# A change to a kernel

A Trainium2 kernel in raw Bass. Each change is traced through the code before it is run; then its result is given, and at the end why.

## The inputs

From the reference program:

~~~python
kernel_name = 'mk_xattn_ffn_d2_seqx_r8_6b820c'
~~~

The reference program's inputs, by name, type and shape:

~~~text
x: float32 [8, 128, 128]
ctx_1024: float32 [8, 128, 128]
mask_BxS2_bk0: bool [8, 128]
L0_xattn_ln_x_w: float32 [128]
L0_xattn_ln_x_b: float32 [128]
L0_xattn_ln_l_w: float32 [128]
L0_xattn_ln_l_b: float32 [128]
L0_xattn_Wq: float32 [128, 512]
L0_xattn_Wkv: float32 [128, 1024]
L0_xattn_q_scale: float32 [64]
L0_xattn_k_scale: float32 [64]
L0_xattn_Wo: float32 [512, 128]
L0_xattn_ln_o_w: float32 [128]
L0_xattn_ln_o_b: float32 [128]
L0_ffn_qweights: int32 [6, 128, 128]
L0_ffn_scales: float32 [6, 128, 8]
L0_ffn_biases: float32 [6, 128]
L0_ffn_lora_a: float32 [6, 32, 128]
L0_ffn_lora_b: float32 [6, 128, 32]
L0_ffn_ln_gamma: float32 [3, 128]
L0_ffn_ln_beta: float32 [3, 128]
L1_xattn_W_qa: float32 [8, 128, 128]
L1_xattn_b_qa: float32 [8, 128]
L1_xattn_W_ka: float32 [8, 128, 128]
L1_xattn_b_ka: float32 [8, 128]
L1_xattn_W_va: float32 [8, 128, 128]
L1_xattn_b_va: float32 [8, 128]
L1_xattn_W_qt: float32 [8, 128, 128]
L1_xattn_b_qt: float32 [8, 128]
L1_xattn_W_kt: float32 [8, 128, 128]
L1_xattn_b_kt: float32 [8, 128]
L1_xattn_W_vt: float32 [8, 128, 128]
L1_xattn_b_vt: float32 [8, 128]
L1_xattn_W_o: float32 [8, 128, 128]
L1_xattn_b_o: float32 [8, 128]
L1_xattn_W_ffn: float32 [8, 128, 128]
L1_xattn_b_ffn: float32 [8, 128]
L1_xattn_gamma: float32 [8, 128]
L1_xattn_beta: float32 [8, 128]
L1_xattn_gating_factor: float32 [8]
L1_ffn_w_gate: float32 [352, 128]
L1_ffn_w_up: float32 [352, 128]
L1_ffn_w_down: float32 [128, 352]
~~~

## The kernel

This version passes the check below. Parts that the changes do not touch are left out, as marked.

~~~python
import math
from contextlib import ExitStack
import numpy as np
import concourse.bass as bass
from concourse import mybir
from concourse.alu_op_type import AluOpType as ALU
F32, F32R, BF16 = mybir.dt.float32, mybir.dt.float32r, mybir.dt.bfloat16
ACT = mybir.ActivationFunctionType
AX = mybir.AxisListType
P = 128
B = 8
D = 128
H = 8
DH0 = 64
DH1 = D // H
# ... lines 16 to 40 left out
def build(nc, x, ctx, mask, wq, wkv, wo, qweights, qscales, lora_a, lora_b, vecs, ropebias, w1, gating,
          w_gate, w_up, w_down, consts, out):
    es = ExitStack()
    with es:
# ... lines 45 to 56 left out
        ident = cst[:, C_ID:C_ID + P]
# ... lines 58 to 62 left out
        x_rows = sb("x_rows", [P, B, D])
        c_rows = sb("c_rows", [P, B, D])
        wq_s = sb("wq_s", [P, H * DH0])
        wkv_s = sb("wkv_s", [P, 2 * H * DH0])
        wo_s = sb("wo_s", [P, PAIRS, D])
# ... lines 68 to 73 left out
        bc = sb("bc", [P, 10, P])
        BC_B1, BC_LNOW, BC_LNOB, BC_BVA, BC_BO, BC_BFFN = 0, 3, 4, 5, 7, 8
# ... lines 76 to 85 left out
        cn = sb("cn", [P, 2, D])
        xl = sb("xl", [P, 2, D])
# ... lines 88 to 109 left out
        y_rows = sb("y_rows", [P, B, D])
        qw_i = qkn[0][:, :, :].rearrange("p a b -> p (a b)")[:, 0:NLIN * D].bitcast(mybir.dt.int32)\
            .rearrange("p (l d) -> p l d", l=NLIN)
        qw_s = sb("qw_s", [P, NLIN, D // GROUP])
# ... lines 114 to 116 left out
        lbT = sb("lbT", [RANK, NLIN, D])
        wffn = sb("wffn", [P, NLIN, D])
        w1_s = qkn[1][:, :, :].rearrange("p a b -> p (a b)")[:, 0:8 * D].rearrange("p (m d) -> p m d", m=8)
        w1T = sb("w1T", [P, 8, D])
        w1rot = sb("w1rot", [P, 4, D])
        gate = sb("gate", [P, 1])
        NWG = 6 * D + FF
# ... lines 124 to 126 left out
        wdT = sb("wdT", [P, 3, D])
# ... lines 128 to 130 left out
        hT = big1[:, 0:1024]
# ... lines 132 to 137 left out
        rows_n = big1[:, 6144:7168].rearrange("p (b d) -> p b d", b=B)
# ... lines 139 to 160 left out
        R = [pb(f"ring{i}", 512) for i in range(2)]
        S = [pb(f"scores{c}", 1024) for c in range(2)]
        O = [pb(f"outs{i}", 512) for i in range(2)]
        banks = [R[0][:, :], R[1][:, :], S[0][:, 0:512], S[0][:, 512:1024], S[1][:, 0:512],
                 S[1][:, 512:1024], O[0][:, :], O[1][:, :]]
        ld = {n: sem(f"ld_{n}") for n in ("cst", "ctx", "x", "vec", "bc", "mask", "wkv", "wq", "wo", "ffn",
                                          "lora", "w1", "fp4")}
        stored = sem("stored")
        vchain = sem("vchain")
# ... lines 170 to 224 left out
        rows_ready = sem("rows_ready")
# ... lines 226 to 233 left out
        hrows_ps = sem("hrows_ps")
        x2_ready = sem("x2_ready")
# ... lines 236 to 240 left out
        rope_sum = sem("rope_sum")
# ... lines 242 to 267 left out
        def _(sp):
# ... lines 269 to 274 left out
            sp.dma_start(x_rows[:, :, :], x_src).then_inc(ld["x"], 16)
# ... lines 276 to 289 left out
            for t in range(B):
                sp.wait_ge(out_rdy, t + 1)
                sp.dma_start(out[t, :, :], x_rows[:, t, :]).then_inc(stored, 16)
            sp.wait_ge(stored, 16 * B)
        @block.gpsimd
        def _(pool):
# ... lines 296 to 312 left out
            def scale_qk(t, par):
                pool.wait_ge(A.xposed, count(t - 2, 2, 3))
                nc.gpsimd.tensor_tensor(
                    qkn[par][:, :, :].rearrange("p k (h d) -> p (k h) d", d=DH0),
                    raw[:, t, :, :].rearrange("p k (h d) -> p (k h) d", d=DH0),
                    rn[:, t, :].unsqueeze(2).broadcast_to([P, 3 * H, DH0]), ALU.mult).then_inc(A.input_ready, 1)
# ... lines 319 to 326 left out
            pool.wait_ge(ld["bc"], 64)
            nc.gpsimd.tensor_tensor(x_rows[:, :, :], x_rows[:, :, :],
                                    bc[:, BC_LNOB, :].unsqueeze(1).broadcast_to([P, B, P]), ALU.add)\
# ... lines 330 to 348 left out
            nc.gpsimd.memset(w4[FF - 2 * P:P, 0:6 * D].rearrange("p (k c i) -> p k c i", k=2, c=3)[:, :, 2, :], 0.0)\
# ... lines 350 to 372 left out
            def stage_q(t, par, k):
                pool.wait_ge(C.shifted, count(t - 2, 1, 2))
                kind = 2 * k + 1
                nc.gpsimd.tensor_tensor(
                    qblk[par][kind].rearrange("p (h n) -> p h n", h=H),
                    q_hl[:, kind, bass.ds(t * P, P)].unsqueeze(1).broadcast_to([P, H, P]),
                    headmask.unsqueeze(2).broadcast_to([P, H, P]), ALU.mult).then_inc(q_lower, 1)
# ... lines 380 to 393 left out
            pool.wait_ge(rows_ready, 2)
            nc.gpsimd.tensor_tensor(x3b, rows_n, bc[:, BC_BO, :].unsqueeze(1).broadcast_to([P, B, P]), ALU.add)\
# ... lines 396 to 420 left out
        def _(act):
# ... lines 422 to 426 left out
            for k, (row, n) in enumerate(((R_BIAS, 1), (R_BIAS + 2, 1), (R_BIAS + 4, 1), (R_LNOW, 6))):
                act.dma_start(bc[:, k:k + n, :], vecs[row:row + n, :].partition_broadcast(P)).then_inc(ld["bc"], 16)
# ... lines 429 to 436 left out
            def save_v(t, half):
                act.wait_ge(projected, count(t, (1, 4)[half], 5))
                nc.scalar.activation(
                    v0[:, t, half, 0:H * V0].rearrange("p (h n) -> p h n", n=V0)[:, :, 0:DH0],
                    banks[(3, 6)[half]].rearrange("p (h d) -> p h d", d=DH0), ACT.Copy).then_inc(v_saved, 1)
# ... lines 442 to 458 left out
            nc.scalar.activation(w1T[:, QA:KT, :], banks[2][:, 0:3 * D], ACT.Copy)
            nc.scalar.activation(w1T[:, KT, :], banks[2][:, 3 * D:4 * D], ACT.Copy, scale=gate[:, :])
            nc.scalar.activation(w1T[:, VA:WF + 1, :], banks[3], ACT.Copy).then_inc(prep_a, 1)
            act.wait_ge(prep_ps, 3)
            nc.scalar.activation(lbT[:, 0:4, :], banks[6][0:RANK, :], ACT.Copy)
            nc.scalar.activation(lbT[:, 4:6, :], banks[7][0:RANK, 0:2 * D], ACT.Copy).then_inc(prep_a, 1)
# ... lines 465 to 472 left out
            def hi_k(t, par, half):
                act.wait_ge(A.xposed, count(t, 1 + half, 3))
                act.wait_ge(A.shifted, count(t - 2, 1, 2))
                nc.scalar.activation(kT_hi[par][:, :, half * P:(half + 1) * P],
                                     R[1 - half][:, :].rearrange("p (k n) -> p k n", n=P), ACT.Copy,
                                     scale=kscol[:, :]).then_inc(A.hi_ready, 1)
            def hi_q(t, par):
                act.wait_ge(A.xposed, count(t, 0, 3))
                for e in range(2):
                    rows = slice(64 * e, 64 * e + 64)
                    last = nc.scalar.activation(qz_hi[par][rows, :, e, :],
                                                R[0][rows, :].rearrange("p (k n) -> p k n", n=P), ACT.Copy)
# ... lines 485 to 489 left out
            def outT(a, t, cols):
                act.wait_ge(a.oT_ps, count(t))
                act.wait_ge(a.y_ps, count(t - 1))
                nc.scalar.activation(oT[:, 0:cols // P, :], R[1][:, 0:cols], ACT.Copy).then_inc(a.oT_ready, 1)
            def save_y(t):
                act.wait_ge(A.y_ps, count(t))
                nc.scalar.activation(y_rows[:, t, :], R[1][:, 0:D], ACT.Copy).then_inc(A.y_ready, 1)
# ... lines 497 to 509 left out
            nc.scalar.activation(wffn[:, 0:4, :], banks[4], ACT.Copy)
            nc.scalar.activation(wffn[:, 4:6, :], banks[5][:, 0:2 * D], ACT.Copy).then_inc(prep_a, 1)
# ... lines 512 to 515 left out
            with act.Fori(0, B // 2 - 1) as i:
                attend0(2 * i + 1, 1, True, True)
                attend0(2 * i + 2, 0, True, True)
            attend0(B - 1, 1, True, False)
            outT(A, B - 1, 512)
            save_y(B - 1)
            def hidden_transposed(g):
                for t in (2 * g, 2 * g + 1):
                    act.wait_ge(hqT_ps, t + 1)
                    if t >= 2:
                        act.wait_ge(dn_ps, t - 1)
                    nc.scalar.activation(hqT[t % 2][:, 0:2 * P], R[t % 2][:, 0:2 * P], ACT.Copy)
                    nc.scalar.activation(hqT[t % 2][0:CW[2], 2 * P:3 * P], R[t % 2][0:CW[2], 2 * P:3 * P],
                                         ACT.Copy).then_inc(hqT_rdy, 1)
            def rows_transposed(n, dst, scale=1.0, bias=0.0):
                act.wait_ge(rowsT_ps, n)
                for g in range(2):
                    last = nc.scalar.activation(dst[:, g * 512:(g + 1) * 512], R[g][:, :], ACT.Identity, bias=bias,
                                                scale=scale)
                last.then_inc(rowsT, 1)
            def upper(n):
                w, g = ROTATIONS[n]
                act.wait_ge(rope_sum, n + 1)
                src = rope_t[n // 4][2 * (n % 2)]
                if w in (KA, KT):
                    m = (KA, KT).index(w)
                    dst = k_hl[:, 4 * g:4 * g + 4, 2 * m, :]
                    nc.scalar.activation(dst.bitcast(F32R), src.rearrange("p (b n) -> p b n", n=P), ACT.Copy)
                    nc.scalar.activation(k_bf[:, m, g * 512:(g + 1) * 512], src, ACT.Copy).then_inc(rope_hi, 1)
                else:
                    nc.scalar.activation(q_hl[:, 2 * (QA, QT).index(w), g * 512:(g + 1) * 512].bitcast(F32R), src,
                                         ACT.Copy).then_inc(rope_hi, 1)
            act.wait_ge(ctxT_ps, 1)
            for g in range(2):
                last = nc.scalar.activation(ctxT[:, g * 512:(g + 1) * 512], banks[2 + g], ACT.Copy)
            last.then_inc(ctxT_rdy, 1)
            rows_transposed(1, hT)
            for blk in range(3):
                for g in range(2):
                    n = 2 * blk + g + 1
                    act.wait_ge(upT_ps, n)
                    nc.scalar.activation(gT[g], banks[4 + g], ACT.Gelu, bias=vcol[:, R_BETA + blk:R_BETA + blk + 1],
                                         scale=vcol[:, R_GAMMA + blk:R_GAMMA + blk + 1]).then_inc(gelu, 1)
                for g in range(2):
                    act.wait_ge(down_ps, 2 * blk + g + 1)
                    nc.scalar.activation(hT[:, g * 512:(g + 1) * 512], banks[6 + g], ACT.Identity,
# ... lines 562 to 567 stand in the diff
                upper(n)
            act.wait_ge(w4T_ps, 1)
            for k in range(2):
                for c, width in enumerate(CW):
                    nc.scalar.activation(wguT[:, k, c * P:c * P + width], banks[2 + k][:, c * P:c * P + width], ACT.Copy)
            for c, width in enumerate(CW):
                last = nc.scalar.activation(wdT[0:width, c, :], R[0][0:width, c * P:(c + 1) * P], ACT.Copy)
            last.then_inc(w4T_rdy, 1)
            def narrow_q(t, par, k):
                act.wait_ge(C.scored, count(t - 2, 3, 4))
                act.wait_ge(q_spread, count(t, k, 2))
                nc.scalar.activation(q_bf[par][:, k, :, :].rearrange("p h n -> p (h n)"),
                                     qblk[par][2 * k].bitcast(F32), ACT.Copy).then_inc(q_narrow, 1)
            def transposed_z(t, par):
                act.wait_ge(C.oT_ps, count(t + 1))
                act.wait_ge(zff_ps, count(t - 2))
                nc.scalar.activation(zT[par], R[1][:, P:2 * P], ACT.Identity, bias=vcol[:, R_B1:R_B1 + 1],
                                     scale=vcol[:, R_G1:R_G1 + 1]).then_inc(zT_ready, 1)
            def attend1(t, par, behind, more):
                if more >= 1:
                    narrow_q(t + 1, 1 - par, 1)
                exponentials(C, t, 0, 0.0)
                if behind >= 2:
                    transposed_z(t - 2, par)
                if behind >= 1:
                    outT(C, t - 1, P)
                exponentials(C, t, 1, 0.0)
                if more >= 2:
                    narrow_q(t + 2, par, 0)
            narrow_q(0, 0, 0)
            narrow_q(0, 0, 1)
            upper(6)
            narrow_q(1, 1, 0)
            upper(7)
            attend1(0, 0, 0, 2)
            attend1(1, 1, 1, 2)
            with act.Fori(1, B // 2 - 1) as i:
                attend1(2 * i, 0, 2, 2)
                attend1(2 * i + 1, 1, 2, 2)
            attend1(B - 2, 0, 2, 1)
            attend1(B - 1, 1, 2, 0)
            def rows_quantized(g):
                act.wait_ge(xqT_ps, g + 1)
                nc.scalar.activation(xqT[g], R[g][:, :], ACT.Copy).then_inc(xqT_rdy, 1)
            def silus(t):
                act.wait_ge(gu_ps, t + 1)
                nc.scalar.activation(sil[t % 2], banks[2 + 2 * (t % 2)][:, 0:FF], ACT.Silu).then_inc(silu, 1)
            rows_quantized(0)
# ... lines 616 to 634 left out
        def _(dve):
# ... lines 636 to 642 left out
            nc.vector.tensor_copy(ident_bf[:, :], ident)
# ... lines 644 to 646 left out
            nc.vector.tensor_scalar(mask_f[:, :], mask_u8[:, :], MASKED, -MASKED, ALU.mult, ALU.add)
            dve.wait_ge(zeroed, 1)
            nc.vector.tensor_scalar(maskrow[0:1, :, 0:P], maskr_u8[:, :].rearrange("o (b t) -> o b t", b=B),
                                    MASKED, -MASKED, ALU.mult, ALU.add)
# ... lines 651 to 669 left out
            nc.vector.tensor_scalar(vpe[:, 0:B], mv[:, 0:B, 1], EPS, None, ALU.add).then_inc(statd, 1)
            dve.wait_ge(prep_a, 1)
            link(nc.vector.tensor_scalar(gate[:, :], gate[:, :], 1.0, None, ALU.add))
            nc.vector.reciprocal(gate[:, :], gate[:, :]).then_inc(prep_v, 1)
            dve.wait_ge(ld["x"], 16)
            for t in range(B, 2 * B):
                last = nc.vector.bn_stats(stat[:, t, :], x_rows[:, t - B, :])
# ... lines 677 to 680 left out
            nc.vector.tensor_scalar(vpe[:, B:2 * B], mv[:, B:2 * B, 1], 1.0 + EPS, EPS * EPS, ALU.mult, ALU.add)\
                .then_inc(statd, 1)
            dve.wait_ge(ld["ffn"], 32)
            link(nc.vector.tensor_scalar(w_deq, qw_i, 1.0 / 7.5, -1.0, ALU.mult, ALU.add))
            nc.vector.tensor_tensor(w_deq.rearrange("p l (g c) -> p (l g) c", c=GROUP),
                                    w_deq.rearrange("p l (g c) -> p (l g) c", c=GROUP),
                                    qw_s[:, :, :].rearrange("p l g -> p (l g)").unsqueeze(2)
                                    .broadcast_to([P, NLIN * D // GROUP, GROUP]), ALU.mult).then_inc(prep_v, 1)
# ... lines 689 to 696 left out
            def normalize(t, par):
# ... lines 698 to 700 left out
                nc.vector.tensor_scalar(xl[:, par, :], x_rows[:, t, :], mv[:, t + B, 0:1], rstd[:, bass.ds(t + B, 1)],
                                        ALU.subtract, ALU.mult).then_inc(ln_ready, 1)
            def save_qk(t, k):
                dve.wait_ge(squared, count(t, k, 3))
                nc.vector.tensor_copy(raw[:, t, k, :], banks[(2, 4, 5)[k]]).then_inc(copied, 1)
                nc.vector.tensor_reduce(ssq[:, t, k * H:(k + 1) * H],
                                        sq[:, k * 512:(k + 1) * 512].rearrange("p (h d) -> p h d", d=DH0),
                                        axis=AX.X, op=ALU.add).then_inc(summed, 1)
# ... lines 709 to 743 left out
            def max_operand(a, t, par):
                dve.wait_ge(a.maxT, count(t))
                dve.wait_ge(a.shifted, count(t - 2, 1, 2))
                nc.vector.tensor_tensor(mblk[par][0:H, :, :],
                                        R[1][0:H, 0:P].unsqueeze(1).broadcast_to([H, 4, P]),
                                        cst[0:H, C_M4:C_M4 + 4].unsqueeze(2).broadcast_to([H, 4, P]),
                                        ALU.mult).then_inc(a.mblk_ready, 1)
            def divide(a, t, g, dh):
# ... lines 752 to 756 left out
                nc.vector.tensor_tensor(
                    o_rows[:, 4 * g * dh:4 * (g + 1) * dh].rearrange("p (h d) -> p h d", d=dh), heads[:, :, 0:dh],
                    rden[:, 4 * g:4 * g + 4].unsqueeze(2).broadcast_to([P, 4, dh]), ALU.mult).then_inc(a.divided, 1)
            def moments(src, at, tiles, eps_scale=1.0):
                for t in range(tiles):
                    last = nc.vector.bn_stats(stat[:, at + t, :], src[:, t, :])
                link(last)
                for t in range(tiles):
                    last = nc.vector.bn_aggr(mv[:, at + t, :], stat[:, at + t, :])
                link(last)
                nc.vector.tensor_scalar(vpe[:, at:at + tiles], mv[:, at:at + tiles, 1], EPS, None, ALU.add)\
                    .then_inc(statd, 1)
            def normalized(n, dst, src, at, tiles):
                dve.wait_ge(powed, n)
                for t in range(tiles):
                    last = nc.vector.tensor_scalar(dst[:, t, :], src[:, t, :], mv[:, at + t, 0:1],
                                                   rstd[:, at + t:at + t + 1], ALU.subtract, ALU.mult)
                return last
            def along(v, tiles=B):
                return v.unsqueeze(1).broadcast_to([P, tiles, P])
            def quantize_levels(src, n, between=None):
# ... lines 778 to 780 left out
                spread = lambda v: v[:, 0:blocks].unsqueeze(2).broadcast_to([P, blocks, GROUP])
# ... lines 782 to 791 left out
                link(nc.vector.tensor_tensor(sum_, ratio, step, ALU.add))
# ... lines 793 to 796 left out
            def levels_scaled(dst, levels, n):
                as_blocks = lambda v: v.rearrange("p (b c) -> p b c", c=GROUP)
                return nc.vector.tensor_tensor(
                    as_blocks(dst), as_blocks(levels),
                    sc4[:, 0:n // GROUP].unsqueeze(2).broadcast_to([P, n // GROUP, GROUP]), ALU.mult)
# ... lines 802 to 807 left out
            def y_variance(t, par):
                dve.wait_ge(y_moments, count(t, 1, 3))
                nc.vector.tensor_scalar(vpe[:, bass.ds(t, 1)], mv[:, par, 1:2], EPS, None, ALU.add).then_inc(y_moments, 1)
            def residual(t, par):
                nc.vector.scalar_tensor_tensor(out=y_rows[:, t, :], in0=y_rows[:, t, :], scalar=mv[:, par, 0:1],
                                               in1=bc[:, BC_LNOW, :], op0=ALU.subtract, op1=ALU.mult)\
# ... lines 814 to 816 left out
                nc.vector.scalar_tensor_tensor(out=x_rows[:, t, :], in0=y_rows[:, t, :],
                                               scalar=rstd[:, bass.ds(t, 1)], in1=x_rows[:, t, :], op0=ALU.mult,
                                               op1=ALU.add).then_inc(x_moments, 1)
            def x_sums(t, par):
                nc.vector.bn_stats(stat[:, 2 + par, :], x_rows[:, t, :]).then_inc(x_moments, 1)
            def x_mean(t, par):
                nc.vector.bn_aggr(mv[:, 2 + par, :], stat[:, 2 + par, :]).then_inc(x_moments, 1)
            def x_variance(t, par):
                dve.wait_ge(x_moments, count(t, 3, 5))
                nc.vector.tensor_scalar(vpe[:, bass.ds(t + B, 1)], mv[:, 2 + par, 1:2], EPS, None, ALU.add)\
                    .then_inc(x_moments, 1)
            def x_rows_normed(t, par):
                dve.wait_ge(x_powed, count(t))
                nc.vector.tensor_scalar(y_rows[:, t, :], x_rows[:, t, :], mv[:, 2 + par, 0:1], rstd[:, bass.ds(t + B, 1)],
# ... lines 831 to 869 left out
            dve.wait_ge(ld["bc"], 64)
# ... lines 871 to 905 left out
            for k in range(4):
                dve.wait_ge(v1_ps, k + 1)
                last = nc.vector.tensor_tensor(
                    v1[:, 2 * k:2 * k + 2, :, 0:H * V1].rearrange("p b c (h n) -> p (b c) h n", n=V1)[:, :, :, 0:DH1],
                    banks[4 + k].rearrange("p (c h d) -> p c h d", c=4, d=DH1),
                    bc[:, BC_BVA:BC_BVA + 2, :].rearrange("p c (h d) -> p c h d", d=DH1).unsqueeze(1)
                    .broadcast_to([P, 2, 2, H, DH1]), ALU.add)
                last.then_inc(v1_rdy, 1)
            as4 = lambda v: v.rearrange("p (b n) -> p b n", n=P)
            def rotation(n):
                w, g = ROTATIONS[n]
                cos, sin = (2, 3) if w in (KA, KT) else (0, 1)
                t0, t1 = rope_t[n // 4][2 * (n % 2)], rope_t[n // 4][2 * (n % 2) + 1]
                straight, turned = rope_banks(n)
                dve.wait_ge(rope_ps, n + 1)
                if n >= 2:
                    dve.wait_ge(rope_rdy, n - 1)
                nc.vector.scalar_tensor_tensor(out=as4(t0), in0=as4(banks[straight]),
                                               scalar=vcol[:, R_BQA + w:R_BQA + w + 1],
                                               in1=along(rope[:, cos, :], 4), op0=ALU.add, op1=ALU.mult)
                link(nc.vector.scalar_tensor_tensor(out=as4(t1), in0=as4(banks[turned]), scalar=rbcol[:, w:w + 1],
                                                    in1=along(rope[:, sin, :], 4), op0=ALU.add, op1=ALU.mult))
                nc.vector.tensor_tensor(t0, t0, t1, ALU.add).then_inc(rope_sum, 1)
            def rotation_parts(n):
                w, g = ROTATIONS[n]
                m = (KA, KT, QA, QT).index(w)
                t0 = rope_t[n // 4][2 * (n % 2)]
                dve.wait_ge(rope_hi, n + 1)
                if m < 2:
                    hi, lo = k_hl[:, 4 * g:4 * g + 4, 2 * m, :], k_hl[:, 4 * g:4 * g + 4, 2 * m + 1, :]
                    nc.vector.tensor_tensor(lo.bitcast(F32R), as4(t0), hi, ALU.subtract).then_inc(rope_rdy, 1)
                else:
                    hi = q_hl[:, 2 * (m - 2), g * 512:(g + 1) * 512]
                    lo = q_hl[:, 2 * (m - 2) + 1, g * 512:(g + 1) * 512]
                    nc.vector.tensor_tensor(lo.bitcast(F32R), t0, hi, ALU.subtract).then_inc(rope_rdy, 1)
            for blk in range(3):
                for g in range(2):
                    n = 2 * blk + g + 1
                    dve.wait_ge(up_ps, n)
                    moments(banks[2 + g].rearrange("p (t d) -> p t d", d=D), 4 * g, 4)
                for g in range(2):
                    n = 2 * blk + g + 1
                    rows = banks[2 + g].rearrange("p (t d) -> p t d", d=D)
                    if n > 2:
                        dve.wait_ge(upT_ps, n - 2)
                    normalized(2 + n, yn[g].rearrange("p (t d) -> p t d", d=D), rows, 4 * g, 4).then_inc(up_norm, 1)
                if blk:
                    rotation_parts(blk - 1)
# ... lines 954 to 967 stand in the diff
            rotation(4)
            rotation(5)
            rotation_parts(4)
            rotation_parts(5)
            def spread_q(t, par, k):
                dve.wait_ge(C.shifted, count(t - 2, k, 2))
                nc.vector.tensor_tensor(
                    qblk[par][2 * k].rearrange("p (h n) -> p h n", h=H),
                    q_hl[:, 2 * k, bass.ds(t * P, P)].unsqueeze(1).broadcast_to([P, H, P]),
                    headmask.unsqueeze(2).broadcast_to([P, H, P]), ALU.mult).then_inc(q_spread, 1)
            def save_z(t):
                dve.wait_ge(C.y_ps, count(t))
                nc.vector.tensor_tensor(z_rows[:, t, :], R[1][:, 0:D], x3b[:, t, :], ALU.add).then_inc(C.y_ready, 1)
            def z_sums(t, par):
                nc.vector.bn_stats(stat[:, par, :], z_rows[:, t, :]).then_inc(z_moments, 1)
            def z_mean(t, par):
                nc.vector.bn_aggr(mv[:, par, :], stat[:, par, :]).then_inc(z_moments, 1)
            def z_variance(t, par):
                dve.wait_ge(z_moments, count(t, 1, 3))
                nc.vector.tensor_scalar(vpe[:, bass.ds(t, 1)], mv[:, par, 1:2], EPS, None, ALU.add).then_inc(z_moments, 1)
            def z_normalized(t, par):
                dve.wait_ge(z_powed, count(t))
                dve.wait_ge(C.oT_ps, count(t - 1))
                nc.vector.tensor_scalar(zn[par], z_rows[:, t, :], mv[:, par, 0:1], rstd[:, bass.ds(t, 1)],
                                        ALU.subtract, ALU.mult).then_inc(z_normed, 1)
            def x4_biased(t):
                dve.wait_ge(zff_ps, count(t))
                nc.vector.tensor_tensor(z_rows[:, t, :], R[1][:, D:2 * D], bc[:, BC_BFFN, :], ALU.add)\
                    .then_inc(x4_moments, 1)
            def x4_added(t):
                dve.wait_ge(x4_moments, count(t, 0, 5))
                nc.vector.scalar_tensor_tensor(out=x_rows[:, t, :], in0=z_rows[:, t, :], scalar=0.0,
                                               in1=x_rows[:, t, :], op0=ALU.max, op1=ALU.add).then_inc(x4_moments, 1)
            def x4_sums(t, par):
                nc.vector.bn_stats(stat[:, 2 + par, :], x_rows[:, t, :]).then_inc(x4_moments, 1)
            def x4_mean(t, par):
                nc.vector.bn_aggr(mv[:, 2 + par, :], stat[:, 2 + par, :]).then_inc(x4_moments, 1)
            def x4_variance(t, par):
                dve.wait_ge(x4_moments, count(t, 3, 5))
                nc.vector.tensor_copy(means[:, bass.ds(t, 1)], mv[:, 2 + par, 0:1])
                nc.vector.tensor_scalar(vpe[:, bass.ds(t + B, 1)], mv[:, 2 + par, 1:2], EPS, None, ALU.add)\
                    .then_inc(x4_moments, 1)
            def attend1_vecs(t, par, behind, more):
                if more >= 2:
                    spread_q(t + 2, par, 0)
                maximum(C, t + 1, 1 - par, 0)
                if behind >= 1:
                    save_z(t - 1)
                if behind >= 2:
                    x4_biased(t - 2)
                if behind >= 1:
                    dve.wait_ge(C.y_ready, count(t - 1))
                maximum(C, t + 1, 1 - par, 1)
                if behind >= 1:
                    z_sums(t - 1, 1 - par)
                if behind >= 2:
                    x4_added(t - 2)
                    dve.wait_ge(x4_moments, count(t - 2, 1, 5))
                if behind >= 1:
                    dve.wait_ge(z_moments, count(t - 1, 0, 3))
                maximum(C, t + 1, 1 - par, 2)
                if behind >= 1:
                    z_mean(t - 1, 1 - par)
                if behind >= 2:
                    x4_sums(t - 2, par)
                    dve.wait_ge(x4_moments, count(t - 2, 2, 5))
                maximum(C, t + 1, 1 - par, 3)
                if behind >= 1:
                    z_variance(t - 1, 1 - par)
                if behind >= 2:
                    x4_mean(t - 2, par)
                divide(C, t, 0, DH1)
                max_operand(C, t + 1, 1 - par)
                if behind >= 2:
                    x4_variance(t - 2, par)
                if more >= 2:
                    spread_q(t + 2, par, 1)
                divide(C, t, 1, DH1)
                if behind >= 1:
                    z_normalized(t - 1, 1 - par)
            dve.wait_ge(rope_rdy, 6)
            spread_q(0, 0, 0)
            spread_q(0, 0, 1)
            rotation(6)
            rotation_parts(6)
            maximum(C, 0, 0, 0)
            maximum(C, 0, 0, 1)
            maximum(C, 0, 0, 2)
            maximum(C, 0, 0, 3)
            max_operand(C, 0, 0)
            spread_q(1, 1, 0)
            spread_q(1, 1, 1)
            rotation(7)
# ... lines 1061 to 1066 stand in the diff
                attend1_vecs(2 * i + 1, 1, 2, 2)
            def x4_normalized(g):
                for t in range(4 * g, 4 * g + 4):
                    dve.wait_ge(x4_powed, count(t))
                    last = nc.vector.tensor_scalar(rows_n[:, t, :], x_rows[:, t, :], means[:, t:t + 1],
                                                   rstd[:, B + t:B + t + 1], ALU.subtract, ALU.mult)
                link(last)
            x4_normalized(0)
            attend1_vecs(B - 2, 0, 2, 1)
            def quantize_rows(g, between=None):
                at = slice(g * 512, (g + 1) * 512)
                levels = quantize_levels(rows_n.rearrange("p b d -> p (b d)")[:, at], 512, between)
                dve.wait_ge(vchain, done[0])
                levels_scaled(xq[:, at], levels, 512).then_inc(xq_rdy, 1)
            def z_rest(t, par):
                dve.wait_ge(C.y_ready, count(t))
                z_sums(t, par)
                dve.wait_ge(z_moments, count(t, 0, 3))
                z_mean(t, par)
                z_variance(t, par)
            def x4_rest(t, par):
                x4_biased(t)
                x4_added(t)
                dve.wait_ge(x4_moments, count(t, 1, 5))
                x4_sums(t, par)
                dve.wait_ge(x4_moments, count(t, 2, 5))
                x4_mean(t, par)
                x4_variance(t, par)
            def gated(t):
                dve.wait_ge(silu, t + 1)
                at = (t % 2) * FF
                nc.vector.tensor_tensor(hidden[(t // 2) % 2][:, at:at + FF], sil[t % 2],
                                        banks[3 + 2 * (t % 2)][:, 0:FF], ALU.mult).then_inc(hid, 1)
            def quantize_hidden(g, between=None):
                dve.wait_ge(hid, 2 * g + 2)
                if g >= 2:
                    dve.wait_ge(hqT_ps, 2 * g - 2)
                levels = quantize_levels(hidden[g % 2], 2 * FF, between)
                dve.wait_ge(vchain, done[0])
                levels_scaled(hq[g % 2], levels, 2 * FF).then_inc(hq_rdy, 1)
            def add_ffn(g):
                for t in (2 * g, 2 * g + 1):
                    dve.wait_ge(dn_ps, t + 1)
                    nc.vector.tensor_tensor(x_rows[:, t, :], banks[6 + t % 2][:, 0:D], x_rows[:, t, :], ALU.add)\
                        .then_inc(out_rdy, 1)
            def rows_of_next_to_last():
                save_z(B - 2)
# ... lines 1114 to 1138 left out
        def _(pe):
            mm = nc.tensor.matmul
            pe.wait_ge(vchain, 1)
            pe.wait_ge(ld["vec"], 32)
            nc.tensor.transpose(R[0][:, 0:NVEC], vec_rows[:, :], ident[0:NVEC, 0:NVEC])
            nc.tensor.transpose(R[0][:, 32:36], rb_rot[:, :], ident[0:4, 0:4])
            nc.tensor.transpose(R[0][:, 40:40 + B], mask_f[:, :], ident[0:B, 0:B]).then_inc(prep_ps, 1)
            pe.wait_ge(ld["w1"], 32)
            for m in range(8):
                last = nc.tensor.transpose(banks[2 + m // 4][:, (m % 4) * P:(m % 4 + 1) * P], w1_s[:, m, :], ident)
            last.then_inc(prep_ps, 1)
            pe.wait_ge(ld["lora"], 48)
            for l in range(NLIN):
                last = nc.tensor.transpose(banks[6 + l // 4][0:RANK, (l % 4) * P:(l % 4 + 1) * P], lb_rows[:, l, :],
                                           ident)
            last.then_inc(prep_ps, 1)
            def transposes(t, par):
                pe.wait_ge(ln_ready, count(t))
                pe.wait_ge(lnT_ready, count(t - 2, 1, 2))
                nc.tensor.transpose(R[par][:, 0:P], cn[:, par, :], ident)
                nc.tensor.transpose(R[par][:, P:2 * P], xl[:, par, :], ident).then_inc(xposed, 1)
            def project(t, par, more):
# ... lines 1161 to 1163 left out
                mm(banks[2], cT[par][:, :], wkv_s[:, 0:512], start=True, stop=True).then_inc(projected, 1)
                pe.wait_ge(v_saved, count(t - 1, 0, 2))
                mm(banks[3], cT[par][:, :], wkv_s[:, 512:1024], start=True, stop=True).then_inc(projected, 1)
# ... lines 1167 to 1171 left out
                mm(banks[4], lT[par][:, :], wq_s[:, :], start=True, stop=True).then_inc(projected, 1)
                pe.wait_ge(copied, count(t - 1, 2, 3))
                pe.wait_ge(squared, count(t - 1, 2, 3))
                mm(banks[5], lT[par][:, :], wkv_s[:, 0:512], start=True, stop=True).then_inc(projected, 1)
                pe.wait_ge(v_saved, count(t - 1, 1, 2))
                mm(banks[6], lT[par][:, :], wkv_s[:, 512:1024], start=True, stop=True).then_inc(projected, 1)
# ... lines 1178 to 1190 left out
            for l in range(NLIN):
                dst = banks[4 + l // 4][:, (l % 4) * P:(l % 4 + 1) * P]
                mm(dst, w_deq[:, l, :], ident, start=True, stop=False)
                last = mm(dst, la_s[l // 4][:, l % 4, :], lbT[:, l, :], start=False, stop=True)
            last.then_inc(prep_ps, 1)
            def qk_transposes(t, par, which):
# ... lines 1197 to 1204 left out
                for pair in range(PAIRS):
                    last = nc.tensor.transpose(R[which % 2][:, pair * P:(pair + 1) * P],
                                               qkn[par][:, (1, 0, 2)[which], pair * P:(pair + 1) * P], ident)
# ... lines 1208 to 1213 left out
            def scores_for_max(t, par, pair):
# ... lines 1215 to 1218 left out
                mm(R[bank][:, :], row0hot[:, :], maskrow[:, t, :].unsqueeze(1).broadcast_to([P, 2, 2 * P]),
                   start=True, stop=False)
                for e in range(2):
                    last = mm(R[bank][:, e * 256:(e + 1) * 256], qz_hi[par][:, pair, e, :], kT_hi[par][:, pair, :],
                              start=False, stop=(e == 1))
                last.then_inc(A.scored, 1)
            def max_transpose(a, t, par):
                pe.wait_ge(a.maxed, count(t, 3, 4))
                mm(R[1][0:H, 0:P], negmax[par][:, :], ident_bf[:, :], start=True, stop=True).then_inc(a.maxT, 1)
            def shifted_scores0(t, par, half, g):
# ... lines 1229 to 1232 left out
                mm(bank, grouphot[:, g, :], mblk[par][:, :, :], start=True, stop=False)
                for pair in (2 * g, 2 * g + 1):
                    dst = S[half][:, pair * 256:(pair + 1) * 256]
                    keys = slice(half * P, (half + 1) * P)
                    mm(dst, kT_hi[par][:, pair, keys], qz_hi[par][:, pair, :, :], start=False, stop=False)
                    mm(dst, kT_hi[par][:, pair, keys], qz_lo[par][:, pair, :, :], start=False, stop=False)
                    last = mm(dst, kT_lo[par][:, pair, keys], qz_hi[par][:, pair, :, :], start=False,
# ... lines 1240 to 1242 left out
            def mix(a, t, pair, v, width):
# ... lines 1244 to 1247 left out
                for h in (2 * pair, 2 * pair + 1):
                    for half in range(2):
                        last = mm(O[pair // 2][:, (h % 4) * VN:(h % 4 + 1) * VN], probs[half][:, h, :],
                                  v[:, t, half, h * width:h * width + VN], start=(half == 0), stop=(half == 1))
                last.then_inc(a.mixed, 1)
            def out_transposes(a, t, tiles):
                pe.wait_ge(a.divided, count(t, 1, 2))
                for k in range(tiles):
                    last = nc.tensor.transpose(R[1][:, k * P:(k + 1) * P], o_rows[:, k * P:(k + 1) * P], ident)
                last.then_inc(a.oT_ps, 1)
            def project_out0(t):
                pe.wait_ge(A.oT_ready, count(t))
                for pair in range(PAIRS):
                    last = mm(R[1][:, 0:D], oT[:, pair, :], wo_s[:, pair, :], start=(pair == 0),
# ... lines 1262 to 1270 left out
                shifted_scores0(t, par, 1, 0)
                if more:
                    qk_transposes(t + 1, 1 - par, 2)
                shifted_scores0(t, par, 1, 1)
                if before:
                    if more:
                        pe.wait_ge(A.lo_ready, count(t + 1, 1, 3))
                    out_transposes(A, t - 1, PAIRS)
                if more:
                    scores_for_max(t + 1, 1 - par, 0)
                if before:
                    project_out0(t - 1)
                if more:
                    scores_for_max(t + 1, 1 - par, 1)
                mix(A, t, 0, v0, V0)
                if more:
                    scores_for_max(t + 1, 1 - par, 2)
                mix(A, t, 1, v0, V0)
                if more:
                    scores_for_max(t + 1, 1 - par, 3)
                mix(A, t, 2, v0, V0)
                if more:
                    max_transpose(A, t + 1, 1 - par)
                mix(A, t, 3, v0, V0)
            for which in range(3):
                qk_transposes(0, 0, which)
            for pair in range(4):
                scores_for_max(0, 0, pair)
            max_transpose(A, 0, 0)
            attend0_mms(0, 0, False, True)
            pe.wait_ge(ld["wo"], 16)
            with pe.Fori(0, B // 2 - 1) as i:
                attend0_mms(2 * i + 1, 1, True, True)
                attend0_mms(2 * i + 2, 0, True, True)
            attend0_mms(B - 1, 1, True, False)
            pe.wait_ge(A.y_ready, count(B - 2))
            out_transposes(A, B - 1, PAIRS)
            project_out0(B - 1)
            pe.wait_ge(A.expd, count(B - 1, 1, 2))
            for t in range(B):
                last = nc.tensor.transpose(banks[2 + t // 4][:, (t % 4) * P:(t % 4 + 1) * P], c_rows[:, t, :], ident)
            last.then_inc(ctxT_ps, 1)
            pe.wait_ge(ctxT_rdy, 1)
            pe.wait_ge(A.divided, count(B - 1, 1, 2))
            for t in range(B):
                last = mm(banks[4 + t // 2][:, (t % 2) * 256:(t % 2 + 1) * 256], ctxT[:, t * P:(t + 1) * P],
# ... lines 1317 to 1322 stand in the diff
                last = nc.tensor.transpose(R[t // 4][:, (t % 4) * P:(t % 4 + 1) * P], y_rows[:, t, :], ident)
            last.then_inc(rowsT_ps, 1)
            pe.wait_ge(rowsT, 1)
            def rotation_products(n):
                w, g = ROTATIONS[n]
                src = (ctxT if w in (KA, KT) else x3T)[:, g * 512:(g + 1) * 512]
                if n in (1, 2):
                    pe.wait_ge(rope_sum, n)
                elif n >= 5:
                    pe.wait_ge(rope_sum, n - 1)
# ... lines 1333 to 1344 stand in the diff
                    if n > 2:
                        pe.wait_ge(h_ready, n - 2)
                    for t in range(4):
                        last = mm(banks[2 + g][:, t * P:(t + 1) * P], hT[:, (4 * g + t) * P:(4 * g + t + 1) * P],
                                  wffn[:, 2 * blk, :], start=False, stop=t == 3)
                    last.then_inc(up_ps, 1)
                rotation_products(blk)
                for g in range(2):
                    if blk == 0:
                        pe.wait_ge(v1_rdy, g + 3)
                    mm(banks[6 + g], ident, hT[:, g * 512:(g + 1) * 512], start=True, stop=False)
                for g in range(2):
                    n = 2 * blk + g + 1
                    pe.wait_ge(up_norm, n)
                    if n > 2:
                        pe.wait_ge(gelu, n - 2)
                    else:
                        pe.wait_ge(v1_rdy, n)
                    for t in range(4):
                        last = nc.tensor.transpose(banks[4 + g][:, t * P:(t + 1) * P], yn[g][:, t * P:(t + 1) * P],
                                                   ident)
                    last.then_inc(upT_ps, 1)
                    if blk < 2:
                        up_bias(blk + 1, g)
                for g in range(2):
# ... lines 1370 to 1382 stand in the diff
                    last = nc.tensor.transpose(R[g][:, (t % 4) * P:(t % 4 + 1) * P], rows_n[:, t, :], ident)
# ... lines 1384 to 1389 stand in the diff
            for k in range(2):
                for c, width in enumerate(CW):
                    nc.tensor.transpose(banks[2 + k][:, c * P:c * P + width],
                                        w4q[0:width, (3 * k + c) * D:(3 * k + c + 1) * D], ident[0:width, 0:width])
            for c, width in enumerate(CW):
                last = nc.tensor.transpose(R[0][0:width, c * P:(c + 1) * P],
                                           w4q[:, 768 + c * P:768 + c * P + width], ident)
            last.then_inc(w4T_ps, 1)
            def scores_for_max1(t, par, pair):
                bank = PAIR_BANK[pair]
                if pair == 0:
                    pe.wait_ge(q_narrow, count(t, 1, 2))
                bank_free(C, t, pair)
                for e in range(2):
                    for k in range(2):
                        last = mm(R[bank][:, e * 256 + k * P:e * 256 + (k + 1) * P],
                                  q_bf[par][:, k, 2 * pair + e, :], k_bf[:, k, bass.ds(t * P, P)], start=True,
                                  stop=True)
                last.then_inc(C.scored, 1)
            def shifted_scores1(t, par, half):
                pe.wait_ge(C.mblk_ready, count(t))
                pe.wait_ge(k_staged, count(t))
                pe.wait_ge(q_lower, count(t, 1, 2))
                pe.wait_ge(C.expd, count(t - 1, half, 2))
                for g in range(2):
                    bank = S[half][:, g * 512:(g + 1) * 512]
                    cols = slice(g * 512, (g + 1) * 512)
                    k_hi, k_lo = k_st[par][:, 2 * half, :], k_st[par][:, 2 * half + 1, :]
                    q_hi, q_lo = qblk[par][2 * half][:, cols], qblk[par][2 * half + 1][:, cols]
                    mm(bank, grouphot[:, g, :], mblk[par][:, :, :], start=True, stop=False)
                    mm(bank, k_hi, q_hi, start=False, stop=False)
                    mm(bank, k_hi, q_lo, start=False, stop=False)
                    last = mm(bank, k_lo, q_hi, start=False, stop=True)
                last.then_inc(C.shifted, 1)
            def z_and_out_transposes(t, par):
                pe.wait_ge(z_normed, count(t))
                pe.wait_ge(C.mblk_ready, count(t + 2))
                nc.tensor.transpose(R[1][:, P:2 * P], zn[par], ident)
                out_transposes(C, t + 1, 1)
            def last_linear(t, par):
                pe.wait_ge(zT_ready, count(t))
                mm(R[1][:, D:2 * D], zT[par], w1T[:, WF, :], start=True, stop=True).then_inc(zff_ps, 1)
            def project_out1(t):
                pe.wait_ge(C.oT_ready, count(t))
                mm(R[1][:, 0:D], oT[:, 0, :], w1T[:, WO, :], start=True, stop=True).then_inc(C.y_ps, 1)
            def attend1_mms(t, par, behind, more):
                shifted_scores1(t, par, 0)
                if behind >= 2:
                    z_and_out_transposes(t - 2, par)
# ... lines 1439 to 1474 left out
            def gate_up(t):
                if t >= 2:
                    pe.wait_ge(hid, t - 1)
                for k in range(2):
                    last = mm(banks[2 + 2 * (t % 2) + k][:, 0:FF], xqT[t // 4][:, (t % 4) * P:(t % 4 + 1) * P],
                              wguT[:, k, :], start=True, stop=True)
                last.then_inc(gu_ps, 1)
            def down(g):
                pe.wait_ge(hq_rdy, g + 1)
                for t in (2 * g, 2 * g + 1):
# ... lines 1485 to 1487 left out
                    for c, width in enumerate(CW):
                        last = nc.tensor.transpose(R[t % 2][0:width, c * P:(c + 1) * P],
                                                   hq[g % 2][:, at + c * P:at + c * P + width], ident)
                    last.then_inc(hqT_ps, 1)
                for t in (2 * g, 2 * g + 1):
# ... lines 1493 to 1495 left out
                    for c, width in enumerate(CW):
                        last = mm(banks[6 + t % 2][:, 0:D], hqT[t % 2][0:width, c * P:(c + 1) * P],
                                  wdT[0:width, c, :], start=(c == 0), stop=(c == 2))
                    last.then_inc(dn_ps, 1)
            def quantized_to_T(g):
                pe.wait_ge(xq_rdy, g + 1)
                for t in range(4):
                    last = nc.tensor.transpose(R[g][:, t * P:(t + 1) * P], xq[:, (4 * g + t) * P:(4 * g + t + 1) * P],
                                               ident)
# ... lines 1505 to 1509 left out
            nc.tensor.transpose(R[1][:, P:2 * P], zn[0], ident)
# ... lines 1511 to 1519 left out
            nc.tensor.transpose(R[1][:, P:2 * P], zn[1], ident).then_inc(zT_ps, 1)
# ... lines 1521 to 1550 left out
def kernel(**i):
# ... lines 1552 to 1578 left out
    out = nc.dram_tensor("out_rows", (B, P, D), F32, kind="ExternalOutput").ap()
# ... lines 1580 to 1582 left out
~~~

## The check

Each version is built for the chip and then run in the instruction-level simulator with its race detector on. The run must end, and the outputs must be finite and agree with the reference within bounds. A version can fail by a data race, a semaphore race, a deadlock, NaN or inf, wrong values, a read of memory that it has not written, or a refusal by the build. The simulator fills memory that was never written with NaN and refuses most reads of bytes that still belong to an earlier tile. The race detector takes semaphore waits and drains, with what follows from them, as order. Queue order serves between TensorE's matmuls and transposes, except in the row-tile case below; on another engine it does not order a compute instruction's write after an earlier compute instruction's read, whatever the distance. It also counts as data races, when nothing orders them, two engines on one PSUM bank and 32-partition quadrant, reads included; two matmuls from different row tiles of one tiling mode into one bank and quadrant; and two Pool instructions in which different Q7 cores both read or both write the same 16 partitions, the cores being counted from each operand's start partition. A wait on an engine's compute instruction covers its earlier compute instructions. Most reads of SBUF or PSUM bytes last written under another tensor's name are refused, padding included.

## Change 1, to the kernel above

~~~diff
--- before.py
+++ after.py
@@ -562,6 +562,10 @@
                                          bias=vcol[:, R_BIAS + 2 * blk + 1:R_BIAS + 2 * blk + 2]).then_inc(h_ready, 1)
                 upper(blk)
             for g in range(2):
+                act.wait_ge(hrows_ps, g + 1)
+                nc.scalar.activation(x_rows[:, 4 * g:4 * g + 4, :].rearrange("p t d -> p (t d)"), banks[4 + g],
+                                     ACT.Copy).then_inc(x2_ready, 1)
+            for g in range(2):
                 act.wait_ge(rowsT_ps, 2 + g)
                 nc.scalar.activation(x3T[:, g * 512:(g + 1) * 512], R[g][:, :], ACT.Copy).then_inc(rowsT, 1)
             for n in range(3, 6):
@@ -954,14 +958,11 @@
                 rotation(blk)
             for g in range(2):
                 dve.wait_ge(hrows_ps, g + 1)
-                part = x_rows[:, 4 * g:4 * g + 4, :]
-                nc.vector.tensor_tensor(part, R[g][:, :].rearrange("p (t d) -> p t d", d=D), part, ALU.add)\
-                    .then_inc(x2_ready, 1)
-                dve.wait_ge(x2_ready, g + 1)
-                moments(part, 4 * g, 4)
+                moments(banks[4 + g].rearrange("p (t d) -> p t d", d=D), 4 * g, 4)
             rotation_parts(2)
             for g in range(2):
-                normalized(9 + g, rows_n[:, 4 * g:4 * g + 4, :], x_rows[:, 4 * g:4 * g + 4, :], 4 * g, 4)\
+                normalized(9 + g, rows_n[:, 4 * g:4 * g + 4, :],
+                           banks[4 + g].rearrange("p (t d) -> p t d", d=D), 4 * g, 4)\
                     .then_inc(rows_ready, 1)
             rotation(3)
             rotation_parts(3)
@@ -1061,6 +1062,7 @@
             rotation_parts(7)
             attend1_vecs(0, 0, 0, 2)
             dve.wait_ge(x3b_ready, 1)
+            dve.wait_ge(x2_ready, 2)
             attend1_vecs(1, 1, 1, 2)
             with dve.Fori(1, B // 2 - 1) as i:
                 attend1_vecs(2 * i, 0, 2, 2)
@@ -1317,6 +1319,11 @@
                           w1T[:, VA:VT + 1, :], start=True, stop=True)
                 if t % 2:
                     last.then_inc(v1_ps, 1)
+            def up_bias(blk, g):
+                mm(banks[2 + g].rearrange("p (t d) -> p t d", d=D), ident,
+                   bc[:, BC_B1 + blk, :].unsqueeze(1).broadcast_to([P, 4, P]), start=True, stop=False)
+            up_bias(0, 0)
+            up_bias(0, 1)
             pe.wait_ge(A.y_ready, count(B - 1))
             for t in range(B):
                 pe.wait_ge(x_normed, count(t))
@@ -1333,12 +1340,7 @@
                 straight, turned = rope_banks(n)
                 mm(banks[straight], w1T[:, w, :], src, start=True, stop=True)
                 mm(banks[turned], w1rot[:, w, :], src, start=True, stop=True).then_inc(rope_ps, 1)
-            def up_bias(blk, g):
-                mm(banks[2 + g].rearrange("p (t d) -> p t d", d=D), ident,
-                   bc[:, BC_B1 + blk, :].unsqueeze(1).broadcast_to([P, 4, P]), start=True, stop=False)
             pe.wait_ge(prep_v, 4)
-            up_bias(0, 0)
-            up_bias(0, 1)
             for blk in range(3):
                 for g in range(2):
                     n = 2 * blk + g + 1
@@ -1370,13 +1372,17 @@
                     n = 2 * blk + g + 1
                     pe.wait_ge(gelu, n)
                     mm(banks[6 + g], wffn[:, 2 * blk + 1, :], gT[g], start=False, stop=True).then_inc(down_ps, 1)
-            pe.wait_ge(rope_sum, 3)
+            for g in range(2):
+                mm(banks[4 + g], ident, x_rows[:, 4 * g:4 * g + 4, :].rearrange("p t d -> p (t d)"),
+                   start=True, stop=False)
             for g in range(2):
                 pe.wait_ge(h_ready, 5 + g)
                 for t in range(4 * g, 4 * g + 4):
-                    last = nc.tensor.transpose(R[g][:, (t % 4) * P:(t % 4 + 1) * P], hT[:, t * P:(t + 1) * P], ident)
+                    last = mm(banks[4 + g][:, (t % 4) * P:(t % 4 + 1) * P], hT[:, t * P:(t + 1) * P], ident,
+                              start=False, stop=t % 4 == 3)
                 last.then_inc(hrows_ps, 1)
             rotation_products(3)
+            pe.wait_ge(rope_sum, 3)
             for g in range(2):
                 pe.wait_ge(rows_ready, g + 1)
                 for t in range(4 * g, 4 * g + 4):
@@ -1384,6 +1390,9 @@
                 last.then_inc(rowsT_ps, 1)
             for g in range(2):
                 pe.wait_ge(rowsT, 2 + g)
+                if g == 0:
+                    pe.wait_ge(x2_ready, 2)
+                    pe.wait_ge(rows_ready, 2)
                 rotation_products(4 + 2 * g)
                 rotation_products(5 + 2 * g)
             pe.wait_ge(w4q_rdy, 1)
~~~

### Trace

1. Hunks in order.
- ACT: a new loop waits `hrows_ps` g+1, copies `banks[4 + g]` to `x_rows[:, 4g:4g+4]`, and increments `x2_ready`.
- DVE: the add into `x_rows` and its `x2_ready` wait go. `moments` and `normalized(9 + g)` now read `banks[4 + g]`.
- DVE: `dve.wait_ge(x2_ready, 2)` is added before `attend1_vecs(1, 1, 1, 2)`.
- PE: the `up_bias` definition and its calls (0,0) and (0,1) move up, ahead of the `A.y_ready` wait. They touch banks 2 and 3 and read `bc`.
- PE: after block 2, `x_rows` times `ident` opens groups in banks 4 and 5. The hT transposes become matmuls into those groups, and `rope_sum` 3 is waited for later.
- PE: waits on `x2_ready` 2 and `rows_ready` 2 are added before `rotation_products(4)`.

2. Early `up_bias`: are banks 2 and 3 free? Their last use is the c_rows transposes, `banks[2 + t // 4]`, read by ACT into `ctxT`. PE passes `pe.wait_ge(ctxT_rdy, 1)` before the v1 products, and `last.then_inc(ctxT_rdy, 1)` sits on the second copy, covering the first. The v1 products write `banks[4 + t // 2]`, so banks 4 to 7 only. The banks are free.

3. Early `up_bias`: is `bc` loaded? The call no longer stands behind `prep_v` 4. PE has passed `A.divided` for tile B-1, incremented by DVE. DVE's printed `dve.wait_ge(ld["bc"], 64)` stands after the helper definitions, but the calls of the attention loop lie in omitted lines 871 to 905. If it stands ahead of them, as its place suggests, the order follows. What `prep_v` 4 covers is also not printed. This place stays partly open and carries no finding.

4. Accumulation in banks 2 and 3: `start=True` over 512 columns sets the bits, then the hT matmuls use `start=False`. Nothing printed writes those banks between, so the sum holds.

5. New groups in banks 4 and 5: who used them last? In block 2 the transposes of `yn[g]` write `banks[4 + g]`; ACT reads them with Gelu and increments `gelu`. PE waits `gelu` 5 and 6 in the down loop before the new matmuls. PE cannot overtake those readers.

6. Is `x_rows` ready as the moving operand? DVE's `residual` part writes it, `x_rows_normed` reads it on the same engine and produces `y_rows`, and PE waits `x_normed, count(t)` for every t before the y transposes. That wait covers the earlier DVE writes. Shape: [128, 512] fp32 moving, one bank out, which is legal.

7. Group order within bank 4: `start=True` over 512 columns, then four matmuls at columns 0, 128, 256 and 384 with `start=False`. Each computes hT-slice transposed times `ident`, so it adds the transposed rows to x. No second `first_mm` clears the bits. The value is x plus h, as before.

8. ACT writes `x_rows` after `hrows_ps` 1. Could that precede PE's read of `x_rows`? Both opening matmuls are issued before the instruction that increments `hrows_ps` to 1, and the Trainium skill's tensor page says matmuls complete in program order. The write is ordered after the read.

9. Who touches bank 4 after `hrows_ps` reaches 1? ACT: `act.wait_ge(hrows_ps, g + 1)`, then `nc.scalar.activation(x_rows..., banks[4 + g], ACT.Copy)`. DVE: `dve.wait_ge(hrows_ps, g + 1)`, then `moments(banks[4 + g]...)`, whose `bn_stats` reads four 128-column pieces over 128 partitions. Both engines read bank 4 in all four quadrants. Is there an order between them?

10. Test for order, g = 0. On ACT the preceding instruction is `upper(2)`, which waits `rope_sum` 3; that increment comes from DVE's `rotation(2)`, before `moments`, so it orders only earlier DVE work. On DVE, between `rotation(2)` and `bn_stats` of bank 4 the only wait is `hrows_ps` 1. The copy increments `x2_ready`, which DVE first waits for in `dve.wait_ge(x2_ready, 2)`, after `attend1_vecs(0, 0, 0, 2)`. That is long after `moments`. `rotation_parts(2)` waits `rope_hi` 3, which ACT posts in `upper(2)`, before the copy. ACT waits for no `statd` or `rows_ready` before its copy. Nothing puts either read first.

11. The g = 1 trip repeats it on bank 5: ACT waits `hrows_ps` 2, DVE waits `hrows_ps` 2, then both read. `normalized(9)` and `normalized(10)` read the same banks again behind `powed`, whose producer is not printed; whatever it is, the `moments` reads stand unordered.

12. Is read against read harmless here? The Trainium skill's PSUM page says ScalarE and VectorE reads of one bank and quadrant collide, reads included, with an error raised and wrong data returned on the chip. The check counts the same pair as a data race. The older code kept such pairs apart, as in `dve.wait_ge(squared, count(t, k, 3))` ahead of DVE's copy from banks 2, 4 and 5. The removed version read `R[g]` from DVE alone, so this pair is new.

13. Later places. `rotation_products(3)` is issued right after `hrows_ps`; `rope_banks` is not printed. The waits before `rotation_products(4)` fit a layout in which product 3 uses other banks than 4 and 5, and this cannot be settled from the printed lines.

14. Cycles: `rope_sum` 3 comes from `rotation(2)`, which depends on block 2 products already issued. `rows_ready` needs `hrows_ps`, `rope_hi` 3 and `powed`. `x2_ready` needs `hrows_ps`. None depends on a later printed PE instruction, so no deadlock shows. ACT's `rowsT` copies come after its x2 copies, and PE's waits agree with that.

15. Late readers of `x_rows`: `x4_added(0)` runs in `attend1_vecs(2, …)`, after the `x2_ready` 2 wait on DVE. That write-to-read order holds.

16. Weighing: arithmetic, accumulation bits and waits on PE hold as far as printed. The ACT copy and DVE `bn_stats` share bank 4, then bank 5, with only a common `hrows_ps` wait and no mutual order on any schedule. The forecast is a PSUM bank race first, ahead of the open questions on `bc` and `rope_banks`.

Verdict before the run: it fails with a data race (chance of passing: 4 in 100).

### Result

The version failed with a data race.

~~~text
PsumBankConflict: PSUM bank conflict (core 0): Activation READ(scores1) and the earlier DVE READ(scores1) both use PSUM bank 4, partitions 0-31, and nothing orders them: the earlier instruction is DVE instruction #399 and engine Activation is only synchronized with DVE instructions through #395.
Prior Instruction I-2004 : DVE BNStats out=[dt.float32@stat_set+18:[[96, 128], [1, 6]]] in=[dt.float32@scores1_set+384:[[1024, 128], [1, 128]]]  update:S[vchain]++1
Current Instruction I-852 : ACT Activation wait:S[hrows_ps]>=1 out=[dt.float32@x_rows_set:[[1024, 128], [1, 512]]] in=[dt.float32@scores1_set:[[1024, 128], [1, 512]], 0, 1, 0] func=ActivationFunctionType.Copy  update:S[x2_ready]++1
~~~

## Trying a fix

Steps 9 to 12 found this fault. I-2004 is DVE's `bn_stats` at column 384 of bank 4 (#399); I-852 is the ACT copy behind `hrows_ps` 1, synchronized only through #395. The copy must follow DVE's reads per bank; `rows_ready` g+1 covers `moments` and `normalized`.

~~~diff
--- before.py
+++ after.py
@@ -564,4 +564,5 @@
             for g in range(2):
                 act.wait_ge(hrows_ps, g + 1)
+                act.wait_ge(rows_ready, g + 1)
                 nc.scalar.activation(x_rows[:, 4 * g:4 * g + 4, :].rearrange("p t d -> p (t d)"), banks[4 + g],
                                      ACT.Copy).then_inc(x2_ready, 1)
~~~

`rows_ready` 1 follows every DVE read of bank 4, and 2 every read of bank 5, so both copies are ordered. The new risk is a cycle: `rows_ready` needs `rope_hi` 3, which `upper(2)` posts before the copies, and `powed`, which no printed ACT line in this stretch supplies. PE's transposes need no `x2_ready`. Product 3 likely avoids banks 4 and 5. Unprinted `rope_banks` and later faults leave moderate doubt; passing is likely. Chance of passing: 87 in 100.

The patched version passed the check.

The run confirms that ordering each ACT copy behind DVE's reads removes the race, and the check found no second fault; it was not run on a chip. The patch cures the fault: each bank's copy now comes after the reads of that bank in `moments` and `normalized`, and the rest of the change stays. "every read of bank 5" is too wide: `gated` later reads `banks[3 + 2 * (t % 2)]`, bank 5 for odd t. Whether DVE reads bank 4 again in a later `rotation` depends on the unprinted `rope_banks`. The bank layout of product 3 was a guess.

## Why change 1 failed

The Trainium skill's PSUM page gives the deciding rule: two engines may not read one bank and quadrant at once. Before the change the rows lay in `R[g]` and DVE alone read them, so a wait on TensorE was enough. A chip would be harmed where the reads overlap: the same page measures ScalarE read with VectorE read raising `PSUM_COLLISION`, colliding readers mostly getting wrong data.

The trace in hindsight. Steps 9 and 10 decided it and hold. The message confirms the pair for g = 0; the bank 5 trip of step 11 was not reported separately, and the added wait orders it too.

Step 3 rested on left-out lines 871 to 905 and on the unprinted poster of `prep_v` 4, step 13 on the unprinted `rope_banks`. The patched version keeps the early `up_bias` and the rows in banks 4 and 5, and it passed, so neither doubt hid a fault that the check finds. The trace named no second fault, and none showed.

To carry over. When a change gives a second engine a read of a PSUM bank, look for a wait that orders the two readers against each other; a shared wait on the TensorE producer does not order them against each other, and reads of one bank and quadrant by two engines collide where they overlap in time.
